# A change to a kernel

A Trainium2 kernel in raw Bass. Each change is traced through the code before it is run; then its result is given, and at the end why.

## The inputs

From the reference program:

~~~python
kernel_name = 'mk_metaformer_d1_conv_nchw256_r4_a75ec5'
_drawn_inputs = setup_inputs
def setup_inputs(seed: int=0):
    np.random.seed(seed)
    _w = jnp.asarray
    def _rec_inputs():
        import jax
        import jax.numpy as jnp
        _gk = jax.random.key(seed)
        x = 7.22e-05 + 1 * jax.random.normal(jax.random.fold_in(_gk, 1), (8, 64, 16, 16), jnp.float32)
        return x
    x = _rec_inputs()
    def _L0_conv_setup():
        import jax, jax.numpy as jnp
        import numpy as np
        key = jax.random.key(seed)
        ks = jax.random.split(key, 7)
        B, C, H, W = (8, 64, 16, 16)
        Ck, Cv, Co = (32, 32, 64)
        s = lambda fan_in: 1.0 / np.sqrt(fan_in)
        return {'x': jax.random.normal(ks[0], (B, C, H, W), dtype=jnp.float32), 'w_kq': jax.random.normal(ks[1], (Ck, C), dtype=jnp.float32) * s(C), 'b_kq': jax.random.normal(ks[2], (Ck,), dtype=jnp.float32) * s(C), 'w_v': jax.random.normal(ks[3], (Cv, C), dtype=jnp.float32) * s(C), 'b_v': jax.random.normal(ks[4], (Cv,), dtype=jnp.float32) * s(C), 'w_o': jax.random.normal(ks[5], (Co, Cv), dtype=jnp.float32) * s(Cv), 'b_o': jax.random.normal(ks[6], (Co,), dtype=jnp.float32) * s(Cv)}
    _L0_conv_all = _L0_conv_setup()
    _L0_conv_in = {k: v for k, v in _L0_conv_all.items() if k in ('w_kq', 'b_kq', 'w_v', 'b_v', 'w_o', 'b_o')}
    del _L0_conv_all
    def _L0_ffn_setup():
        import jax, jax.numpy as jnp
        import numpy as np
        N_EXPERTS = 8
        TOP_K = 2
        key = jax.random.key(seed)
        ks = jax.random.split(key, 5)
        B, T, C, E, H = (8, 512, 64, 8, 682)
        scale = 1.0 / np.sqrt(C)
        return {'x': jax.random.normal(ks[0], (B, T, C), dtype=jnp.float32), 'router_w': jax.random.normal(ks[1], (E, C), dtype=jnp.float32) * scale, 'w1': jax.random.normal(ks[2], (E, H, C), dtype=jnp.float32) * scale, 'w2': jax.random.normal(ks[3], (E, C, H), dtype=jnp.float32) * (1.0 / np.sqrt(H)), 'w3': jax.random.normal(ks[4], (E, H, C), dtype=jnp.float32) * scale}
    _L0_ffn_all = _L0_ffn_setup()
    _L0_ffn_in = {k: v for k, v in _L0_ffn_all.items() if k in ('router_w', 'w1', 'w2', 'w3')}
    del _L0_ffn_all
    return {'x': x, 'L0_conv_w_kq': _L0_conv_in['w_kq'], 'L0_conv_b_kq': _L0_conv_in['b_kq'], 'L0_conv_w_v': _L0_conv_in['w_v'], 'L0_conv_b_v': _L0_conv_in['b_v'], 'L0_conv_w_o': _L0_conv_in['w_o'], 'L0_conv_b_o': _L0_conv_in['b_o'], 'L0_ffn_router_w': _L0_ffn_in['router_w'], 'L0_ffn_w1': _L0_ffn_in['w1'], 'L0_ffn_w2': _L0_ffn_in['w2'], 'L0_ffn_w3': _L0_ffn_in['w3']}
def setup_inputs(seed=0):
    import zlib
    import numpy as np
    out = dict(_drawn_inputs(seed))
    spreads = {}
    factors = {'L0_conv_b_kq': 4.796}
    for name, (base, spread) in spreads.items():
        noise = np.random.default_rng([zlib.crc32(name.encode()), seed]).standard_normal(out[name].shape)
        drawn = base * np.exp(spread * noise) if base else spread * noise
        out[name] = jnp.asarray(drawn.astype(out[name].dtype))
    for name, factor in factors.items():
        out[name] = (out[name] * factor).astype(out[name].dtype)
    return out
~~~

## The kernel

This version passes the check below. Parts that the changes do not touch are left out, as marked.

~~~python
from contextlib import ExitStack
import concourse.bass as bass
from concourse import mybir
F32 = mybir.dt.float32
F32R = mybir.dt.float32r
BF16 = mybir.dt.bfloat16
I32 = mybir.dt.int32
U32 = mybir.dt.uint32
ALU = mybir.AluOpType
ACT = mybir.ActivationFunctionType
AX = mybir.AxisListType
B, C, N = 8, 64, 256
CK = 32
E, H = 8, 682
K_TOP = 2
P = 128
TILES = B * N // P
BLK = 512
NBLK = B * N // BLK
TPB = BLK // P
BPB = BLK // N
EPS = (1e-6, 1e-5)
SLOT = 256
HALVES = SLOT // P
CAP = B * N
NX = (K_TOP * CAP - 1) // SLOT
NT = E + NX
RW = C + 2
ID, GATE = C, C + 1
CHUNKS = -(-H // P)
HP = CHUNKS * P
WW = HP + CHUNKS * C
STEPS = CHUNKS // 2
PARK = K_TOP * CAP
YROWS = PARK + NT * SLOT
WSLOTS = 8
RING = 4
def metaformer(nc, x_tok, projections, value_output, b_o, experts, xs, ys, out):
    with ExitStack() as ctx:
        def sb(name, shape, dt=F32):
            return ctx.enter_context(nc.sbuf_tensor(name, shape, dt))
        def sem(name):
            return ctx.enter_context(nc.semaphore(name))
        bank = [ctx.enter_context(nc.psum_tensor(f"bank{i}", [P, BLK], F32)) for i in range(8)]
        ident = sb("ident", [P, P])
        neg_half = sb("neg_half", [P, TILES])
        ones_row = sb("ones_row", [1, P])
        before = sb("before", [P, P], BF16)
        ones = sb("ones", [P, P], BF16)
        order = sb("order", [P, E])
        base = sb("base", [P, E])
        steps256 = sb("steps256", [P, STEPS + 4])
# ... lines 53 to 63 left out
        x_sb = sb("x_sb", [P, TILES, C])
        x_bias = sb("x_bias", [P, TILES, C])
        t_sb = sb("t_sb", [P, TILES, C])
        xn = sb("xn", [P, TILES, 2, C])
        rows = sb("rows", [P, TILES, K_TOP, RW])
        parts = sb("parts", [P, 2, TILES, 6])
        moments = sb("moments", [P, 2, TILES, 2])
        variance = sb("variance", [P, 2, TILES])
        rstd = sb("rstd", [P, 2, TILES])
        x_hi = sb("x_hi", [P, NBLK, BLK], F32R)
        x_lo = sb("x_lo", [P, NBLK, BLK], F32R)
        t_cols = sb("t_cols", [C, 2, BLK])
        u_sb = sb("u_sb", [P, TILES, C + 1])
        neg_max = sb("neg_max", [P, B, 2])
        bias = sb("bias", [P, C])
        inv_sum = sb("inv_sum", [P, B, 2])
# ... lines 80 to 122 left out
        bk, bv = proj[:, CK + E:], vo[:, 3 * C:]
        x_loaded = [sem("x_loaded_first"), sem("x_loaded_rest")]
        consts_loaded = sem("consts_loaded")
        consts_made, ident_zeroed = sem("consts_made"), sem("ident_zeroed")
        ones_made, tables_made = sem("ones_made"), sem("tables_made")
        dve_step = sem("dve_step")
        dve_consts = sem("dve_consts")
        moments_ready = sem("moments_ready")
        variance_ready = sem("variance_ready")
        rstd_ready = sem("rstd_ready")
        xn_ready = sem("xn_ready")
        xT_done, x_hi_ready, x_lo_ready = sem("xT_done"), sem("x_hi_ready"), sem("x_lo_ready")
        kq_done, kq_hi_ready, kq_lo_ready = sem("kq_done"), sem("kq_hi_ready"), sem("kq_lo_ready")
        kq_stacked = [sem("kq_stacked_act"), sem("kq_stacked_dve")]
        u_done, u_copied = sem("u_done"), sem("u_copied")
        wu_done, bias_done, bias_added = sem("wu_done"), sem("bias_done"), sem("bias_added")
        bias_copied = sem("bias_copied")
# ... lines 140 to 149 left out
        t_cols_ready = sem("t_cols_ready")
        logits_done, logits_read = sem("logits_done"), sem("logits_read")
        taken_ready, carry_ready = sem("taken_ready"), sem("carry_ready")
        rank_done, rank_read = sem("rank_done"), sem("rank_read")
# ... lines 154 to 171 left out
        S_BANK, PT_BANK, O_BANK, U_BANK = bank[0:2], bank[2:4], bank[4], bank[5]
        T_BANK, K_BANK = bank[6], bank[7]
        H1_BANK, H3_BANK, Y_BANK, F_BANK = bank[0:3], bank[3:6], bank[6], bank[7]
        CONST_DMAS = 3
        PER_TILE = 16 * HALVES
        def tiles(k):
            return slice(TPB * k, TPB * (k + 1))
        block = ctx.enter_context(nc.Block())
        @block.sync
        def _(sp):
            own = (tiles(0), slice(TPB, TILES))
            sp.dma_start(x_sb[:, own[0], :], x_tok[:, own[0], :]).then_inc(x_loaded[0], 16)
            sp.dma_start(proj[:], projections).then_inc(consts_loaded, 16)
            sp.dma_start(vo[:], value_output).then_inc(consts_loaded, 16)
            sp.dma_start(bo[:], b_o).then_inc(consts_loaded, 16)
            sp.dma_start(x_sb[:, own[1], :], x_tok[:, own[1], :]).then_inc(x_loaded[1], 16)
            sp.wait_ge(zeros_made, 1)
            for q in range(NBLK):
                sp.dma_start(xs[E * CAP // NBLK * q:E * CAP // NBLK * (q + 1), :].rearrange("(p r) c -> p (r c)", p=P),
                             zeros[:]).then_inc(xs_cleared, 16)
            for e in range(E):
                sp.dma_start(weights[:, e, :], experts[e]).then_inc(w_loaded[e], 16)
            sp.wait_ge(dispatched, 16 * TILES * K_TOP)
            for i in range(E):
                sp.dma_start(x_in[:, i, :, :],
                             xs[CAP * i:CAP * i + SLOT, :].rearrange("(p h) c -> p h c", h=HALVES)
                             ).then_inc(x_in_loaded[i], 16)
            sp.wait_ge(table_ready, 1)
            for i in range(E, NT):
                s = i % WSLOTS
                e = sp.value_load(table[0:1, 0, i - E:i - E + 1], min_val=0, max_val=E - 1)
                r = sp.value_load(table[0:1, 1, i - E:i - E + 1], min_val=0, max_val=E * CAP - SLOT)
                sp.wait_ge(gated, i - WSLOTS + 1)
                sp.dma_start(x_in[:, s, :, :],
                             xs[bass.ds(r, SLOT), :].rearrange("(p h) c -> p h c", h=HALVES)
                             ).then_inc(x_in_loaded[s], 16)
                sp.wait_ge(hid_used, STEPS * (i - WSLOTS + 1))
                sp.dma_start(weights[:, s, :], experts[bass.ds(e, 1)].rearrange("o p c -> p (o c)")
                             ).then_inc(w_loaded[s], 16)
            for r in range(RING):
                sp.wait_ge(y_scattered[r], PER_TILE * len(range(r, NT, RING)))
            by_token = ys[0:PARK, :].rearrange("(p t k) c -> p t k c", t=TILES, k=K_TOP)
            for q in range(NBLK):
                sp.dma_start(y_in[:, tiles(q), :, :], by_token[:, tiles(q), :, :]).then_inc(y_loaded[q], 16)
            for q in range(NBLK):
                sp.wait_ge(result_ready, q + 1)
                for h in range(2):
                    sp.dma_start(out[:, BPB * q:BPB * (q + 1), P * h:P * (h + 1)],
                                 result[C * h:C * (h + 1), BPB * q:BPB * (q + 1), :]).then_inc(stored, 16)
            sp.wait_ge(stored, 16 * 2 * NBLK)
        @block.gpsimd
        def _(pool):
            nc.gpsimd.memset(ident[:], 0.0).then_inc(ident_zeroed, 1)
            nc.gpsimd.memset(neg_half[:], -0.5).then_inc(consts_made, 1)
            nc.gpsimd.memset(zeros[:], 0.0).then_inc(zeros_made, 1)
            pool.wait_ge(ident_zeroed, 1)
            nc.gpsimd.affine_select(out=ident[:], in_=ident[:], compare_op=ALU.not_equal, fill=1.0, base=0,
                                    pattern=[[-1, P]], channel_multiplier=1).then_inc(consts_made, 1)
            def inverse_deviation(norm, k):
                pool.wait_ge(moments_ready, NBLK * norm + k + 1)
                nc.gpsimd.tensor_scalar(variance[:, norm, tiles(k)], moments[:, norm, tiles(k), 1], EPS[norm], None,
                                        ALU.add).then_inc(variance_ready, 1)
                pool.wait_ge(variance_ready, NBLK * norm + k + 1)
                nc.gpsimd.tensor_tensor(rstd[:, norm, tiles(k)], variance[:, norm, tiles(k)], neg_half[:, tiles(k)],
                                        ALU.pow).then_inc(rstd_ready, 1)
            def count_up(dst, pattern, start, per_partition):
                nc.gpsimd.iota(dst, pattern=pattern, base=start, channel_multiplier=per_partition,
                               allow_small_or_imprecise_dtypes=True).then_inc(tables_made, 1)
            def scatter_rows(k):
                pool.wait_ge(pos_ready, k + 1)
                pool.wait_ge(gates_ready, k + 1)
                pool.wait_ge(tn_ready, k + 1)
                if k == 0:
                    pool.wait_ge(xs_cleared, 16 * NBLK)
                for t in range(TPB):
                    for c in range(K_TOP):
                        at = K_TOP * t + c
                        nc.gpsimd.indirect_dma_start(
                            xs, bass.IndirectOffsetOnAxis(ap=pos[:, k, at:at + 1], axis=0),
                            rows[:, TPB * k + t, c, :], None).then_inc(dispatched, 16)
            inverse_deviation(0, 0)
            inverse_deviation(0, 1)
            pool.wait_ge(bias_copied, 1)
            nc.gpsimd.tensor_tensor(x_bias[:], x_sb[:], bias[:].unsqueeze(1).to_broadcast([P, TILES, C]),
                                    ALU.add).then_inc(bias_added, 1)
            for k in range(2, NBLK):
                inverse_deviation(0, k)
            nc.gpsimd.memset(ones[:], 1.0).then_inc(ones_made, 1)
            nc.gpsimd.memset(upto[:], 1.0).then_inc(ones_made, 1)
            count_up(order[:], [[1, E]], 0, 0)
            count_up(carry[:, 0, :], [[CAP // P, E]], 0, 0)
            count_up(rows[:].bitcast(I32)[:, :, :, ID], [[K_TOP, TILES], [1, K_TOP]], 0, TILES * K_TOP)
            pool.wait_ge(ones_made, 2)
            nc.gpsimd.affine_select(out=before[:], in_=ones[:], compare_op=ALU.is_gt, fill=0.0, base=0,
                                    pattern=[[1, P]], channel_multiplier=-1).then_inc(tables_made, 1)
            count_up(base[:], [[CAP, E]], 0, 0)
            count_up(steps256[:], [[SLOT, STEPS + 4]], SLOT, 0)
            count_up(extra_no[:], [[1, NX]], 0, 0)
            count_up(extra_at[:], [[SLOT, NX]], SLOT, 0)
            count_up(slot_no[:], [[1, HALVES]], 0, HALVES)
            count_up(y_row[:], [[SLOT, NT], [1, HALVES]], PARK, HALVES)
            nc.gpsimd.affine_select(out=upto[:], in_=upto[:], compare_op=ALU.is_ge, fill=0.0, base=0,
                                    pattern=[[1, E], [-1, E]], channel_multiplier=0).then_inc(tables_made, 1)
            inverse_deviation(1, 0)
            inverse_deviation(1, 1)
            inverse_deviation(1, 2)
            scatter_rows(0)
            inverse_deviation(1, 3)
            for k in range(1, NBLK):
                scatter_rows(k)
            for i in range(NT):
                pool.wait_ge(gated, i + 1)
                pool.wait_ge(y_row_ready, i + 1)
                for h in range(HALVES):
                    nc.gpsimd.indirect_dma_start(
                        ys, bass.IndirectOffsetOnAxis(ap=y_row[:, i, h:h + 1], axis=0),
                        y_out[:, i % RING, h, :], None).then_inc(y_scattered[i % RING], 16)
        @block.scalar
        def _(act):
            def x_high(k):
                act.wait_ge(xT_done, k + 1)
                nc.scalar.copy(x_hi[:, k, :], T_BANK[:]).then_inc(x_hi_ready, 1)
            def kq_high(k):
                act.wait_ge(kq_done, k + 1)
                if k >= 2:
                    act.wait_ge(sim_done, BPB * (k - 1))
                nc.scalar.activation(kq_left[:, k % 2, :], K_BANK[:], ACT.Identity, bias=bk).then_inc(kq_hi_ready, 1)
            def kq_stack(k):
                act.wait_ge(kq_hi_ready, k + 1)
                for part in (slice(0, CK), slice(2 * CK, 3 * CK)):
                    nc.scalar.copy(kq_right[part, k % 2, :], kq_left[0:CK, k % 2, :]).then_inc(kq_stacked[0], 1)
            def u_copy(k):
                act.wait_ge(u_done, k + 1)
                nc.scalar.copy(u_sb[:, tiles(k), 0:C],
                               U_BANK[:, 0:TPB * C].rearrange("p (t c) -> p t c", c=C)).then_inc(u_copied, 1)
            def exponentials(b):
                act.wait_ge(max_ready, b + 1)
                if b >= 2:
                    act.wait_ge(probsT_done, b - 1)
                for i in range(2):
                    nc.scalar.activation(probs[:, b % 2, i, :], S_BANK[b % 2][:, N * i:N * (i + 1)], ACT.Exp,
                                         bias=neg_max[:, b, i:i + 1]).then_inc(probs_ready, 1)
            def probsT_copy(b):
                act.wait_ge(probsT_done, b + 1)
                if b >= 2:
                    act.wait_ge(attn_done, b - 1)
                nc.scalar.copy(probsT[:, b % 2, :, :], PT_BANK[b % 2][:]).then_inc(probsT_copied[1], 1)
            def t_copy(k):
                act.wait_ge(tnT_done, k + 1)
                if k >= 2:
                    act.wait_ge(logits_done, k - 1)
                nc.scalar.copy(t_cols[:, k % 2, :], T_BANK[0:C, :]).then_inc(t_cols_ready, 1)
            def gate_exponents(k):
                act.wait_ge(shifted, k + 1)
                nc.scalar.activation(expo[:, tiles(k), :], shift[:, tiles(k), :], ACT.Exp).then_inc(exponents, 1)
            x_high(0)
            act.wait_ge(consts_loaded, 16 * CONST_DMAS)
            kq_high(0)
            u_copy(0)
            kq_stack(0)
            exponentials(0)
            exponentials(1)
            x_high(1)
            probsT_copy(1)
            kq_high(1)
            u_copy(1)
            kq_stack(1)
            for k in range(NBLK):
                if k >= 1:
                    probsT_copy(BPB * k + 1)
                if k + 1 < NBLK:
                    exponentials(BPB * (k + 1))
                    exponentials(BPB * (k + 1) + 1)
                if k + 2 < NBLK:
                    x_high(k + 2)
                    kq_high(k + 2)
                    u_copy(k + 2)
                    kq_stack(k + 2)
                if k >= 2:
                    gate_exponents(k - 2)
                if k >= 1:
                    t_copy(k - 1)
            t_copy(NBLK - 1)
            gate_exponents(NBLK - 2)
            gate_exponents(NBLK - 1)
            def columns(i):
                act.wait_ge(x_turned, i + 1)
                if i >= 2:
                    act.wait_ge(h3_done, STEPS * (i - 1))
                nc.scalar.copy(x_cols[:, i % 2, :], F_BANK[:, 0:SLOT]).then_inc(x_cols_ready, 1)
            def silu(g):
                act.wait_ge(h1_done, g + 1)
                if g >= 3:
                    act.wait_ge(hid_done, g - 2)
                nc.scalar.activation(act_sb[:, g % 3, :], H1_BANK[g % 3][:], ACT.Silu).then_inc(silu_done, 1)
            def y_copy(i):
                act.wait_ge(hid_used, STEPS * (i + 1))
                if i >= 2:
                    act.wait_ge(y_turned, i - 1)
                nc.scalar.copy(y_cols[:, i % 2, :], Y_BANK[:, 0:P]).then_inc(y_copied, 1)
            columns(0)
# ... lines 373 to 381 left out
            for q in range(NBLK):
                act.wait_ge(result_turned, q + 1)
                nc.scalar.copy(result[:, BPB * q:BPB * (q + 1), :],
                               bank[q][:, 0:BPB * P].rearrange("p (b n) -> p b n", n=P)).then_inc(result_ready, 1)
        @block.vector
        def _(dve):
            steps = [0]
            def chain(ins):
                steps[0] += 1
                ins.then_inc(dve_step, 1)
                dve.wait_ge(dve_step, steps[0])
            def statistics(norm, k, src):
                for t in range(TPB * k, TPB * (k + 1)):
                    ins = nc.vector.bn_stats(parts[:, norm, t, :], src[:, t, :])
                chain(ins)
                for t in range(TPB * k, TPB * (k + 1)):
                    ins = nc.vector.bn_aggr(moments[:, norm, t, :], parts[:, norm, t, :])
                ins.then_inc(moments_ready, 1)
            def normalise_x(k):
                dve.wait_ge(rstd_ready, k + 1)
                for t in range(TPB * k, TPB * (k + 1)):
                    ins = nc.vector.tensor_scalar(xn[:, t, :, :], x_sb[:, t:t + 1, :].to_broadcast([P, 2, C]), moments[:, 0, t, 0:1],
                                                  rstd[:, 0, t:t + 1], ALU.subtract, ALU.mult)
                ins.then_inc(xn_ready, 1)
            def t_statistics(k):
                dve.wait_ge(t_ready, TPB * (k + 1))
                statistics(1, k, t_sb)
            def normalise_t(k):
                dve.wait_ge(rstd_ready, NBLK + k + 1)
                for t in range(TPB * k, TPB * (k + 1)):
                    ins = nc.vector.tensor_scalar(rows[:, t, :, 0:C], t_sb[:, t:t + 1, :].to_broadcast([P, K_TOP, C]),
                                                  moments[:, 1, t, 0:1], rstd[:, 1, t:t + 1],
                                                  ALU.subtract, ALU.mult)
                ins.then_inc(tn_ready, 1)
            def x_low(k):
                dve.wait_ge(x_hi_ready, k + 1)
                nc.vector.tensor_tensor(x_lo[:, k, :], T_BANK[:], x_hi[:, k, :].bitcast(F32),
                                        ALU.subtract).then_inc(x_lo_ready, 1)
            def kq_low(k):
                dve.wait_ge(kq_hi_ready, k + 1)
                if k >= 2:
                    dve.wait_ge(sim_done, BPB * (k - 1))
                low = kq_left[2 * CK:P, k % 2, :]
                nc.vector.scalar_tensor_tensor(out=low, in0=K_BANK[2 * CK:P, :], scalar=bk[2 * CK:P],
                                               in1=low.bitcast(F32), op0=ALU.add,
                                               op1=ALU.subtract).then_inc(kq_lo_ready, 1)
                dve.wait_ge(kq_lo_ready, k + 1)
                for part in (slice(CK, 2 * CK), slice(3 * CK, P)):
                    nc.vector.tensor_copy(kq_right[part, k % 2, :], kq_left[2 * CK:3 * CK, k % 2, :]
                                          ).then_inc(kq_stacked[1], 1)
            def row_max(b):
                dve.wait_ge(sim_done, b + 1)
                nc.vector.tensor_reduce(neg_max[:, b, :], S_BANK[b % 2][:].rearrange("p (i n) -> p i n", n=N),
                                        AX.X, ALU.max, negate=True).then_inc(max_ready, 1)
            def probsT_copy(b):
                dve.wait_ge(probsT_done, b + 1)
                if b >= 2:
                    dve.wait_ge(attn_done, b - 1)
                nc.vector.tensor_copy(probsT[:, b % 2, :, :], PT_BANK[b % 2][:].rearrange("p (j n) -> p j n", n=N)
                                      ).then_inc(probsT_copied[0], 1)
            def residual(b):
                at = (b % BPB) * 2 * (C + 1)
                o = O_BANK[:, at:at + 2 * (C + 1)].rearrange("p (i c) -> p i c", c=C + 1)
                dve.wait_ge(attn_done, BPB * (b // BPB + 1))
                if b == 0:
                    dve.wait_ge(bias_added, 1)
                nc.vector.reciprocal(inv_sum[:, b, :], o[:, :, C]).then_inc(sum_inverted, 1)
                dve.wait_ge(sum_inverted, b + 1)
                for i in range(2):
                    nc.vector.scalar_tensor_tensor(out=t_sb[:, 2 * b + i, :], in0=o[:, i, 0:C],
                                                   scalar=inv_sum[:, b, i:i + 1], in1=x_bias[:, 2 * b + i, :],
                                                   op0=ALU.mult, op1=ALU.add).then_inc(t_ready, 1)
            def choose(k):
                dve.wait_ge(logits_done, k + 1)
                if k == 0:
                    dve.wait_ge(tables_made, 11)
                logit = U_BANK[:, 0:TPB * E].rearrange("p (t e) -> p t e", e=E)
                for t in range(TPB):
                    ins = nc.vector.max(out=sorted8[:, TPB * k + t, :], in_=logit[:, t, :])
                chain(ins)
                for t in range(TPB):
                    ins = nc.vector.max_index(out=index8[:, t, :], in_max=sorted8[:, TPB * k + t, :],
                                              in_values=logit[:, t, :])
                ins.then_inc(logits_read, 1)
                nc.vector.tensor_tensor(shift[:, tiles(k), :], sorted8[:, tiles(k), :],
                                        sorted8[:, tiles(k), 0:1].to_broadcast([P, TPB, E]),
                                        ALU.subtract).then_inc(shifted, 1)
                dve.wait_ge(logits_read, k + 1)
                chain(nc.vector.tensor_tensor(chosen[:, tiles(k), :, :],
                                              order[:].unsqueeze(1).unsqueeze(1).to_broadcast([P, TPB, K_TOP, E]),
                                              index8[:, :, 0:K_TOP].unsqueeze(3).to_broadcast([P, TPB, K_TOP, E]),
                                              ALU.is_equal))
                nc.vector.tensor_tensor(taken[:, k, :, :], chosen[:, tiles(k), 0, :], chosen[:, tiles(k), 1, :],
                                        ALU.add).then_inc(taken_ready, 1)
                dve.wait_ge(taken_ready, k + 1)
                chain(nc.vector.tensor_reduce(in_block[:], taken[:, k, :, :].rearrange("p t e -> p e t"), AX.X, ALU.add))
                if k >= 1:
                    dve.wait_ge(carry_ready, k)
                nc.vector.tensor_tensor(carry[:, k + 1, :], carry[:, k, :], in_block[:], ALU.add
                                        ).then_inc(carry_ready, 1)
            def weigh(k):
                dve.wait_ge(exponents, k + 1)
                chain(nc.vector.tensor_reduce(total[:, tiles(k)], expo[:, tiles(k), :], AX.X, ALU.add))
                chain(nc.vector.scalar_tensor_tensor(out=share[:, tiles(k)], in0=total[:, tiles(k)], scalar=1e-9,
                                                     in1=expo[:, tiles(k), 1], op0=ALU.mult, op1=ALU.add))
                chain(nc.vector.tensor_tensor(share[:, tiles(k)], share[:, tiles(k)], expo[:, tiles(k), 0], ALU.add))
                chain(nc.vector.reciprocal(share[:, tiles(k)], share[:, tiles(k)]))
                nc.vector.tensor_tensor(rows[:, tiles(k), :, GATE], expo[:, tiles(k), 0:K_TOP],
                                        share[:, tiles(k)].unsqueeze(2).to_broadcast([P, TPB, K_TOP]),
                                        ALU.mult).then_inc(gates_ready, 1)
            def positions(k):
                dve.wait_ge(rank_done, k + 1)
                rank = K_BANK[:, 0:TPB * E].rearrange("p (t e) -> p t e", e=E)
                nc.vector.tensor_tensor(place[:], chosen[:, tiles(k), :, :],
                                        rank.unsqueeze(2).to_broadcast([P, TPB, K_TOP, E]),
                                        ALU.mult).then_inc(rank_read, 1)
                dve.wait_ge(rank_read, k + 1)
                with nc.allow_low_precision(reason="row numbers: whole and below 2^24"):
                    nc.vector.tensor_reduce(pos[:, k, :].rearrange("p (t c) -> p t c", c=K_TOP), place[:], AX.X,
                                            ALU.add).then_inc(pos_ready, 1)
            def occupancy(part):
                count = part.stop - part.start
                dims = [P, count, HALVES]
                chain(nc.vector.tensor_tensor(valid[:, part, :], limit[:, part].unsqueeze(2).to_broadcast(dims),
                                              slot_no[:].unsqueeze(1).to_broadcast(dims), ALU.is_gt))
                nc.vector.tensor_copy(keep[:, part, :], valid[:, part, :]
                                        ).then_inc(keep_ready, 1)
# ... lines 509 to 535 left out
                chain(nc.vector.scalar_tensor_tensor(out=row_at[:], in0=owner[:], scalar=float(CAP), in1=row_at[:],
                                                     op0=ALU.mult, op1=ALU.add))
                chain(nc.vector.tensor_copy(table[:, 0, :], owner[:]))
                nc.vector.tensor_scalar(table[:, 1, :], row_at[:], float(E * CAP - SLOT), None, ALU.min
                                        ).then_inc(table_ready, 1)
                occupancy(slice(E, NT))
            nc.vector.memset(ones_row[:], 1.0).then_inc(dve_consts, 1)
            nc.vector.memset(u_sb[:, :, C:C + 1], 1.0).then_inc(dve_consts, 1)
            dve.wait_ge(x_loaded[0], 16)
            statistics(0, 0, x_sb)
            dve.wait_ge(consts_loaded, 16 * CONST_DMAS)
            whole = proj[:, 0:CK].unsqueeze(1).to_broadcast([P, P // CK, CK])
            chain(nc.vector.tensor_copy(wk[:], whole))
            nc.vector.tensor_tensor(wk[C:P], whole[C:P], wk[C:P].bitcast(F32), ALU.subtract).then_inc(dve_consts, 1)
            normalise_x(0)
            dve.wait_ge(wu_done, 1)
            chain(nc.vector.tensor_copy(wu[:], bank[0][:, 0:C]))
            nc.vector.tensor_tensor(wu[C:P, :], bank[0][C:P, 0:C], wu[C:P, :].bitcast(F32),
                                    ALU.subtract).then_inc(dve_consts, 1)
            dve.wait_ge(bias_done, 1)
            nc.vector.tensor_copy(bias[:], bank[1][:, 0:C]).then_inc(bias_copied, 1)
            x_low(0)
            dve.wait_ge(x_loaded[1], 16)
            statistics(0, 1, x_sb)
            kq_low(0)
# ... lines 561 to 568 left out
            for k in range(NBLK):
                if k >= 1:
                    probsT_copy(BPB * k)
                if k + 1 < NBLK:
                    row_max(BPB * (k + 1))
                    row_max(BPB * (k + 1) + 1)
                if k == 0:
                    normalise_x(2)
                if k >= 1:
                    normalise_t(k - 1)
                if k + 2 < NBLK:
                    x_low(k + 2)
                residual(BPB * k)
                residual(BPB * k + 1)
                t_statistics(k)
                if k + 2 < NBLK:
                    kq_low(k + 2)
                if k + 3 < NBLK:
                    normalise_x(k + 3)
                if k >= 2:
                    weigh(k - 2)
                    positions(k - 2)
                if 1 <= k < NBLK - 1:
                    choose(k - 1)
            normalise_t(NBLK - 1)
            choose(NBLK - 2)
            weigh(NBLK - 2)
            positions(NBLK - 2)
            choose(NBLK - 1)
            weigh(NBLK - 1)
            positions(NBLK - 1)
            tile_table()
            def pair_up(i):
                slot = i % WSLOTS
# ... lines 603 to 637 left out
            for q in range(NBLK):
                dve.wait_ge(y_loaded[q], 16)
                nc.vector.tensor_tensor(total_y[:, tiles(q), :], y_in[:, tiles(q), 0, :], y_in[:, tiles(q), 1, :],
                                        ALU.add).then_inc(pair_added, 1)
                dve.wait_ge(pair_added, q + 1)
                nc.vector.tensor_tensor(total_y[:, tiles(q), :], total_y[:, tiles(q), :], t_sb[:, tiles(q), :],
                                        ALU.add).then_inc(summed, 1)
        @block.tensor
        def _(pe):
            def transpose_x(k):
                pe.wait_ge(xn_ready, k + 1)
                if k >= 1:
                    pe.wait_ge(x_lo_ready, k)
                for t in range(TPB):
                    ins = nc.tensor.transpose(T_BANK[:, P * t:P * (t + 1)], xn[:, TPB * k + t, :, :], ident[:])
                ins.then_inc(xT_done, 1)
            def key_query(k):
                pe.wait_ge(x_hi_ready, k + 1)
                if k >= 1:
                    pe.wait_ge(kq_lo_ready, k)
                nc.tensor.matmul(K_BANK[:], wk[:], x_hi[:, k, :], start=True, stop=False)
                pe.wait_ge(x_lo_ready, k + 1)
                nc.tensor.matmul(K_BANK[:], wk[:], x_lo[:, k, :], start=False, stop=True).then_inc(kq_done, 1)
            def value_out(k):
                if k >= 1:
                    pe.wait_ge(u_copied, k)
                for t in range(TPB):
                    for part, ends_ in ((x_hi, (True, False)), (x_lo, (False, True))):
                        ins = nc.tensor.matmul(U_BANK[:, C * t:C * (t + 1)], part[:, k, P * t:P * (t + 1)],
                                               wu[:], start=ends_[0], stop=ends_[1])
                ins.then_inc(u_done, 1)
            def similarity(b):
                k, i0 = b // BPB, N * (b % BPB)
                pe.wait_ge(kq_stacked[0], 2 * (k + 1))
                pe.wait_ge(kq_stacked[1], 2 * (k + 1))
                if b >= 2:
                    pe.wait_ge(probs_ready, 2 * (b - 1))
                for i in range(2):
                    ins = nc.tensor.matmul(S_BANK[b % 2][:, N * i:N * (i + 1)],
                                           kq_left[:, k % 2, i0 + P * i:i0 + P * (i + 1)],
                                           kq_right[:, k % 2, i0:i0 + N], start=True, stop=True)
                ins.then_inc(sim_done, 1)
            def transpose_probs(b):
                pe.wait_ge(probs_ready, 2 * (b + 1))
                if b >= 2:
                    pe.wait_ge(probsT_copied[b % 2], b // 2)
                for i in range(2):
                    for j in range(2):
                        ins = nc.tensor.transpose(PT_BANK[b % 2][:, N * j + P * i:N * j + P * (i + 1)],
                                                  probs[:, b % 2, i, P * j:P * (j + 1)], ident[:])
                ins.then_inc(probsT_done, 1)
            def attend(b):
                at = (b % BPB) * 2 * (C + 1)
                pe.wait_ge(probsT_copied[b % 2], b // 2 + 1)
                pe.wait_ge(u_copied, b // BPB + 1)
                if b >= 2:
                    pe.wait_ge(t_ready, TPB * (b // BPB))
                for i in range(2):
                    for j in range(2):
                        ins = nc.tensor.matmul(O_BANK[:, at + (C + 1) * i:at + (C + 1) * (i + 1)],
                                               probsT[:, b % 2, j, P * i:P * (i + 1)], u_sb[:, 2 * b + j, :],
                                               start=(j == 0), stop=(j == 1))
                ins.then_inc(attn_done, 1)
            def transpose_t(k):
                pe.wait_ge(tn_ready, k + 1)
                pe.wait_ge(x_lo_ready, NBLK)
                if k >= 1:
                    pe.wait_ge(t_cols_ready, k)
                for t in range(TPB):
                    ins = nc.tensor.transpose(T_BANK[0:C, P * t:P * (t + 1)], rows[:, TPB * k + t, 0, 0:C], ident[:])
                ins.then_inc(tnT_done, 1)
            def route(k):
                pe.wait_ge(t_cols_ready, k + 1)
                pe.wait_ge(u_copied, NBLK)
                if k >= 1:
                    pe.wait_ge(logits_read, k)
                for t in range(TPB):
                    ins = nc.tensor.matmul(U_BANK[:, E * t:E * (t + 1)], t_cols[:, k % 2, P * t:P * (t + 1)],
                                           proj[0:C, CK:CK + E], start=True, stop=True)
                ins.then_inc(logits_done, 1)
            def rank(k):
                pe.wait_ge(taken_ready, k + 1)
                pe.wait_ge(tables_made, 11)
                pe.wait_ge(kq_lo_ready, NBLK)
                if k >= 1:
                    pe.wait_ge(rank_read, k)
                    pe.wait_ge(carry_ready, k)
                nc.tensor.matmul(K_BANK[:, 0:TPB * E], before[:], taken[:, k, :, :], start=True, stop=False)
                for t in range(TPB - 1):
                    nc.tensor.matmul(K_BANK[:, E * (t + 1):TPB * E], ones[:],
                                     taken[:, k, t:t + 1, :].to_broadcast([P, TPB - 1 - t, E]),
                                     start=False, stop=False)
                nc.tensor.matmul(K_BANK[:, 0:TPB * E], ones[:], carry[:, k:k + 1, :].to_broadcast([P, TPB, E]),
                                 start=False, stop=True).then_inc(rank_done, 1)
            pe.wait_ge(consts_loaded, 16 * CONST_DMAS)
            pe.wait_ge(consts_made, 2)
            pe.wait_ge(dve_consts, 2)
            nc.tensor.matmul(bank[0][:, 0:C], wv, wo, start=True, stop=True).then_inc(wu_done, 1)
            nc.tensor.matmul(bank[1][:, 0:C], bv.to_broadcast([CK, P]), wo, start=True, stop=False)
            nc.tensor.matmul(bank[1][:, 0:C], ones_row[:], bo[:], start=False, stop=True).then_inc(bias_done, 1)
            transpose_x(0)
            pe.wait_ge(dve_consts, 4)
            key_query(0)
            value_out(0)
# ... lines 742 to 747 left out
            key_query(1)
            value_out(1)
            for k in range(NBLK):
                if k >= 1:
                    transpose_probs(BPB * k)
                    transpose_probs(BPB * k + 1)
                if k + 1 < NBLK:
                    similarity(BPB * (k + 1))
                    similarity(BPB * (k + 1) + 1)
                attend(BPB * k)
                if k + 2 < NBLK:
                    transpose_x(k + 2)
                attend(BPB * k + 1)
                if k + 2 < NBLK:
                    key_query(k + 2)
                    value_out(k + 2)
                if k >= 1:
                    transpose_t(k - 1)
                if k >= 2:
                    rank(k - 2)
                if k >= 1:
                    route(k - 1)
            transpose_t(NBLK - 1)
            rank(NBLK - 2)
            route(NBLK - 1)
            rank(NBLK - 1)
            pe.wait_ge(logits_read, NBLK)
            pe.wait_ge(carry_ready, NBLK)
            nc.tensor.matmul(U_BANK[:, 0:E], ones[:], carry[:, NBLK, :], start=True, stop=True).then_inc(counted, 1)
            def turn_x(i):
                pe.wait_ge(x_paired, i + 1)
                if i == 0:
                    pe.wait_ge(rank_read, NBLK)
                if i >= 3:
                    pe.wait_ge(gated, i - 2)
# ... lines 783 to 847 left out
def kernel(**inputs):
# ... lines 849 to 858 left out
    arrays = {
        "x_tok": a["x"].reshape(B, C, N // P, P).transpose(3, 0, 2, 1).reshape(P, TILES, C),
        "projections": np.concatenate([np.tile(a["L0_conv_w_kq"].T, (2, 1)), np.tile(a["L0_ffn_router_w"].T, (2, 1)),
                                       np.tile(a["L0_conv_b_kq"], P // CK)[:, None]], axis=1),
# ... lines 863 to 869 left out
    args = [nc.dram_tensor(k, v.shape, F32, kind="ExternalInput").ap() for k, v in arrays.items()]
    out = nc.dram_tensor("out", (B, C, N), F32, kind="ExternalOutput").ap()
    xs = nc.dram_tensor("xs", (E * CAP, RW), F32).ap()
    ys = nc.dram_tensor("ys", (YROWS, C), F32).ap()
# ... lines 874 to 877 left out
~~~

## The check

Each version is built for the chip and then run in the instruction-level simulator with its race detector on. The run must end, and the outputs must be finite and agree with the reference within bounds. A version can fail by a data race, a semaphore race, a deadlock, NaN or inf, wrong values, a read of memory that it has not written, or a refusal by the build. The simulator fills memory that was never written with NaN and refuses most reads of bytes that still belong to an earlier tile.

## Change 1, to the kernel above

~~~diff
--- before.py
+++ after.py
@@ -43,7 +43,6 @@
             return ctx.enter_context(nc.semaphore(name))
         bank = [ctx.enter_context(nc.psum_tensor(f"bank{i}", [P, BLK], F32)) for i in range(8)]
         ident = sb("ident", [P, P])
-        neg_half = sb("neg_half", [P, TILES])
         ones_row = sb("ones_row", [1, P])
         before = sb("before", [P, P], BF16)
         ones = sb("ones", [P, P], BF16)
@@ -68,8 +67,9 @@
         rows = sb("rows", [P, TILES, K_TOP, RW])
         parts = sb("parts", [P, 2, TILES, 6])
         moments = sb("moments", [P, 2, TILES, 2])
-        variance = sb("variance", [P, 2, TILES])
         rstd = sb("rstd", [P, 2, TILES])
+        log_var = sb("log_var", [P, 2, TILES])
+        eps = sb("eps", [P, 2])
         x_hi = sb("x_hi", [P, NBLK, BLK], F32R)
         x_lo = sb("x_lo", [P, NBLK, BLK], F32R)
         t_cols = sb("t_cols", [C, 2, BLK])
@@ -126,10 +126,10 @@
         consts_made, ident_zeroed = sem("consts_made"), sem("ident_zeroed")
         ones_made, tables_made = sem("ones_made"), sem("tables_made")
         dve_step = sem("dve_step")
-        dve_consts = sem("dve_consts")
-        moments_ready = sem("moments_ready")
-        variance_ready = sem("variance_ready")
-        rstd_ready = sem("rstd_ready")
+        dve_consts, eps_made = sem("dve_consts"), sem("eps_made")
+        moments_ready = [sem("moments_x_ready"), sem("moments_t_ready")]
+        log_ready = [sem("log_x_ready"), sem("log_t_ready")]
+        rstd_ready = [sem("rstd_x_ready"), sem("rstd_t_ready")]
         xn_ready = sem("xn_ready")
         xT_done, x_hi_ready, x_lo_ready = sem("xT_done"), sem("x_hi_ready"), sem("x_lo_ready")
         kq_done, kq_hi_ready, kq_lo_ready = sem("kq_done"), sem("kq_hi_ready"), sem("kq_lo_ready")
@@ -222,18 +222,10 @@
         @block.gpsimd
         def _(pool):
             nc.gpsimd.memset(ident[:], 0.0).then_inc(ident_zeroed, 1)
-            nc.gpsimd.memset(neg_half[:], -0.5).then_inc(consts_made, 1)
             nc.gpsimd.memset(zeros[:], 0.0).then_inc(zeros_made, 1)
             pool.wait_ge(ident_zeroed, 1)
             nc.gpsimd.affine_select(out=ident[:], in_=ident[:], compare_op=ALU.not_equal, fill=1.0, base=0,
                                     pattern=[[-1, P]], channel_multiplier=1).then_inc(consts_made, 1)
-            def inverse_deviation(norm, k):
-                pool.wait_ge(moments_ready, NBLK * norm + k + 1)
-                nc.gpsimd.tensor_scalar(variance[:, norm, tiles(k)], moments[:, norm, tiles(k), 1], EPS[norm], None,
-                                        ALU.add).then_inc(variance_ready, 1)
-                pool.wait_ge(variance_ready, NBLK * norm + k + 1)
-                nc.gpsimd.tensor_tensor(rstd[:, norm, tiles(k)], variance[:, norm, tiles(k)], neg_half[:, tiles(k)],
-                                        ALU.pow).then_inc(rstd_ready, 1)
             def count_up(dst, pattern, start, per_partition):
                 nc.gpsimd.iota(dst, pattern=pattern, base=start, channel_multiplier=per_partition,
                                allow_small_or_imprecise_dtypes=True).then_inc(tables_made, 1)
@@ -249,13 +241,11 @@
                         nc.gpsimd.indirect_dma_start(
                             xs, bass.IndirectOffsetOnAxis(ap=pos[:, k, at:at + 1], axis=0),
                             rows[:, TPB * k + t, c, :], None).then_inc(dispatched, 16)
-            inverse_deviation(0, 0)
-            inverse_deviation(0, 1)
+            pool.wait_ge(x_loaded[0], 16)
+            pool.wait_ge(x_loaded[1], 16)
             pool.wait_ge(bias_copied, 1)
             nc.gpsimd.tensor_tensor(x_bias[:], x_sb[:], bias[:].unsqueeze(1).to_broadcast([P, TILES, C]),
                                     ALU.add).then_inc(bias_added, 1)
-            for k in range(2, NBLK):
-                inverse_deviation(0, k)
             nc.gpsimd.memset(ones[:], 1.0).then_inc(ones_made, 1)
             nc.gpsimd.memset(upto[:], 1.0).then_inc(ones_made, 1)
             count_up(order[:], [[1, E]], 0, 0)
@@ -272,12 +262,7 @@
             count_up(y_row[:], [[SLOT, NT], [1, HALVES]], PARK, HALVES)
             nc.gpsimd.affine_select(out=upto[:], in_=upto[:], compare_op=ALU.is_ge, fill=0.0, base=0,
                                     pattern=[[1, E], [-1, E]], channel_multiplier=0).then_inc(tables_made, 1)
-            inverse_deviation(1, 0)
-            inverse_deviation(1, 1)
-            inverse_deviation(1, 2)
-            scatter_rows(0)
-            inverse_deviation(1, 3)
-            for k in range(1, NBLK):
+            for k in range(NBLK):
                 scatter_rows(k)
             for i in range(NT):
                 pool.wait_ge(gated, i + 1)
@@ -288,6 +273,15 @@
                         y_out[:, i % RING, h, :], None).then_inc(y_scattered[i % RING], 16)
         @block.scalar
         def _(act):
+            def inverse_deviation(norm, k):
+                act.wait_ge(moments_ready[norm], k + 1)
+                if k == 0:
+                    act.wait_ge(eps_made, 2)
+                nc.scalar.activation(log_var[:, norm, tiles(k)], moments[:, norm, tiles(k), 1], ACT.Ln,
+                                     bias=eps[:, norm:norm + 1]).then_inc(log_ready[norm], 1)
+                act.wait_ge(log_ready[norm], k + 1)
+                nc.scalar.activation(rstd[:, norm, tiles(k)], log_var[:, norm, tiles(k)], ACT.Exp,
+                                     scale=-0.5).then_inc(rstd_ready[norm], 1)
             def x_high(k):
                 act.wait_ge(xT_done, k + 1)
                 nc.scalar.copy(x_hi[:, k, :], T_BANK[:]).then_inc(x_hi_ready, 1)
@@ -324,11 +318,14 @@
             def gate_exponents(k):
                 act.wait_ge(shifted, k + 1)
                 nc.scalar.activation(expo[:, tiles(k), :], shift[:, tiles(k), :], ACT.Exp).then_inc(exponents, 1)
+            nc.scalar.preload_act_table_set("natural_log_exp_and_others")
+            inverse_deviation(0, 0)
             x_high(0)
             act.wait_ge(consts_loaded, 16 * CONST_DMAS)
             kq_high(0)
             u_copy(0)
             kq_stack(0)
+            inverse_deviation(0, 1)
             exponentials(0)
             exponentials(1)
             x_high(1)
@@ -336,9 +333,12 @@
             kq_high(1)
             u_copy(1)
             kq_stack(1)
+            inverse_deviation(0, 2)
+            inverse_deviation(0, 3)
             for k in range(NBLK):
                 if k >= 1:
                     probsT_copy(BPB * k + 1)
+                    t_copy(k - 1)
                 if k + 1 < NBLK:
                     exponentials(BPB * (k + 1))
                     exponentials(BPB * (k + 1) + 1)
@@ -347,13 +347,12 @@
                     kq_high(k + 2)
                     u_copy(k + 2)
                     kq_stack(k + 2)
-                if k >= 2:
-                    gate_exponents(k - 2)
-                if k >= 1:
-                    t_copy(k - 1)
+                inverse_deviation(1, k)
+                if k >= 1:
+                    gate_exponents(k - 1)
             t_copy(NBLK - 1)
-            gate_exponents(NBLK - 2)
             gate_exponents(NBLK - 1)
+            nc.scalar.preload_act_table(ACT.Silu)
             def columns(i):
                 act.wait_ge(x_turned, i + 1)
                 if i >= 2:
@@ -396,9 +395,9 @@
                 chain(ins)
                 for t in range(TPB * k, TPB * (k + 1)):
                     ins = nc.vector.bn_aggr(moments[:, norm, t, :], parts[:, norm, t, :])
-                ins.then_inc(moments_ready, 1)
+                ins.then_inc(moments_ready[norm], 1)
             def normalise_x(k):
-                dve.wait_ge(rstd_ready, k + 1)
+                dve.wait_ge(rstd_ready[0], k + 1)
                 for t in range(TPB * k, TPB * (k + 1)):
                     ins = nc.vector.tensor_scalar(xn[:, t, :, :], x_sb[:, t:t + 1, :].to_broadcast([P, 2, C]), moments[:, 0, t, 0:1],
                                                   rstd[:, 0, t:t + 1], ALU.subtract, ALU.mult)
@@ -407,7 +406,7 @@
                 dve.wait_ge(t_ready, TPB * (k + 1))
                 statistics(1, k, t_sb)
             def normalise_t(k):
-                dve.wait_ge(rstd_ready, NBLK + k + 1)
+                dve.wait_ge(rstd_ready[1], k + 1)
                 for t in range(TPB * k, TPB * (k + 1)):
                     ins = nc.vector.tensor_scalar(rows[:, t, :, 0:C], t_sb[:, t:t + 1, :].to_broadcast([P, K_TOP, C]),
                                                   moments[:, 1, t, 0:1], rstd[:, 1, t:t + 1],
@@ -539,6 +538,8 @@
                 nc.vector.tensor_scalar(table[:, 1, :], row_at[:], float(E * CAP - SLOT), None, ALU.min
                                         ).then_inc(table_ready, 1)
                 occupancy(slice(E, NT))
+            for norm in range(2):
+                nc.vector.memset(eps[:, norm:norm + 1], EPS[norm]).then_inc(eps_made, 1)
             nc.vector.memset(ones_row[:], 1.0).then_inc(dve_consts, 1)
             nc.vector.memset(u_sb[:, :, C:C + 1], 1.0).then_inc(dve_consts, 1)
             dve.wait_ge(x_loaded[0], 16)
@@ -572,28 +573,24 @@
                 if k + 1 < NBLK:
                     row_max(BPB * (k + 1))
                     row_max(BPB * (k + 1) + 1)
+                if k >= 1:
+                    choose(k - 1)
                 if k == 0:
                     normalise_x(2)
-                if k >= 1:
-                    normalise_t(k - 1)
                 if k + 2 < NBLK:
                     x_low(k + 2)
                 residual(BPB * k)
                 residual(BPB * k + 1)
-                t_statistics(k)
+                if k >= 1:
+                    positions(k - 1)
                 if k + 2 < NBLK:
                     kq_low(k + 2)
                 if k + 3 < NBLK:
                     normalise_x(k + 3)
-                if k >= 2:
-                    weigh(k - 2)
-                    positions(k - 2)
-                if 1 <= k < NBLK - 1:
-                    choose(k - 1)
-            normalise_t(NBLK - 1)
-            choose(NBLK - 2)
-            weigh(NBLK - 2)
-            positions(NBLK - 2)
+                t_statistics(k)
+                normalise_t(k)
+                if k >= 1:
+                    weigh(k - 1)
             choose(NBLK - 1)
             weigh(NBLK - 1)
             positions(NBLK - 1)
@@ -648,6 +645,8 @@
                 pe.wait_ge(xn_ready, k + 1)
                 if k >= 1:
                     pe.wait_ge(x_lo_ready, k)
+                if k >= 3:
+                    pe.wait_ge(t_cols_ready, k - 2)
                 for t in range(TPB):
                     ins = nc.tensor.transpose(T_BANK[:, P * t:P * (t + 1)], xn[:, TPB * k + t, :, :], ident[:])
                 ins.then_inc(xT_done, 1)
@@ -655,12 +654,16 @@
                 pe.wait_ge(x_hi_ready, k + 1)
                 if k >= 1:
                     pe.wait_ge(kq_lo_ready, k)
+                if k >= 3:
+                    pe.wait_ge(rank_read, k - 2)
                 nc.tensor.matmul(K_BANK[:], wk[:], x_hi[:, k, :], start=True, stop=False)
                 pe.wait_ge(x_lo_ready, k + 1)
                 nc.tensor.matmul(K_BANK[:], wk[:], x_lo[:, k, :], start=False, stop=True).then_inc(kq_done, 1)
             def value_out(k):
                 if k >= 1:
                     pe.wait_ge(u_copied, k)
+                if k >= 3:
+                    pe.wait_ge(logits_read, k - 2)
                 for t in range(TPB):
                     for part, ends_ in ((x_hi, (True, False)), (x_lo, (False, True))):
                         ins = nc.tensor.matmul(U_BANK[:, C * t:C * (t + 1)], part[:, k, P * t:P * (t + 1)],
@@ -700,7 +703,7 @@
                 ins.then_inc(attn_done, 1)
             def transpose_t(k):
                 pe.wait_ge(tn_ready, k + 1)
-                pe.wait_ge(x_lo_ready, NBLK)
+                pe.wait_ge(x_lo_ready, min(k + 3, NBLK))
                 if k >= 1:
                     pe.wait_ge(t_cols_ready, k)
                 for t in range(TPB):
@@ -708,7 +711,7 @@
                 ins.then_inc(tnT_done, 1)
             def route(k):
                 pe.wait_ge(t_cols_ready, k + 1)
-                pe.wait_ge(u_copied, NBLK)
+                pe.wait_ge(u_copied, min(k + 3, NBLK))
                 if k >= 1:
                     pe.wait_ge(logits_read, k)
                 for t in range(TPB):
@@ -718,7 +721,7 @@
             def rank(k):
                 pe.wait_ge(taken_ready, k + 1)
                 pe.wait_ge(tables_made, 11)
-                pe.wait_ge(kq_lo_ready, NBLK)
+                pe.wait_ge(kq_lo_ready, min(k + 3, NBLK))
                 if k >= 1:
                     pe.wait_ge(rank_read, k)
                     pe.wait_ge(carry_ready, k)
@@ -730,7 +733,7 @@
                 nc.tensor.matmul(K_BANK[:, 0:TPB * E], ones[:], carry[:, k:k + 1, :].to_broadcast([P, TPB, E]),
                                  start=False, stop=True).then_inc(rank_done, 1)
             pe.wait_ge(consts_loaded, 16 * CONST_DMAS)
-            pe.wait_ge(consts_made, 2)
+            pe.wait_ge(consts_made, 1)
             pe.wait_ge(dve_consts, 2)
             nc.tensor.matmul(bank[0][:, 0:C], wv, wo, start=True, stop=True).then_inc(wu_done, 1)
             nc.tensor.matmul(bank[1][:, 0:C], bv.to_broadcast([CK, P]), wo, start=True, stop=False)
@@ -751,24 +754,23 @@
                 if k >= 1:
                     transpose_probs(BPB * k)
                     transpose_probs(BPB * k + 1)
+                if k >= 1:
+                    transpose_t(k - 1)
                 if k + 1 < NBLK:
                     similarity(BPB * (k + 1))
                     similarity(BPB * (k + 1) + 1)
+                if k >= 1:
+                    route(k - 1)
                 attend(BPB * k)
                 if k + 2 < NBLK:
                     transpose_x(k + 2)
                 attend(BPB * k + 1)
+                if k >= 1:
+                    rank(k - 1)
                 if k + 2 < NBLK:
                     key_query(k + 2)
                     value_out(k + 2)
-                if k >= 1:
-                    transpose_t(k - 1)
-                if k >= 2:
-                    rank(k - 2)
-                if k >= 1:
-                    route(k - 1)
             transpose_t(NBLK - 1)
-            rank(NBLK - 2)
             route(NBLK - 1)
             rank(NBLK - 1)
             pe.wait_ge(logits_read, NBLK)
~~~

### Trace

1. The hunks, in order.
 - Buffers: `neg_half` and `variance` go; `log_var` [P,2,16] and `eps` [P,2] come.
 - Semaphores: `moments_ready` and `rstd_ready` become lists by norm; `log_ready` and `eps_made` are new; `variance_ready` goes.
 - Pool: `inverse_deviation` and the `neg_half` memset leave; two `x_loaded` waits arrive before `x_bias`; the scatter loop is plain.
 - ScalarE: `inverse_deviation` by Ln and Exp, two table preloads, `t_copy` and `gate_exponents` earlier.
 - VectorE: `eps` memsets; `choose`, `positions`, `weigh`, `t_statistics`, `normalise_t` reordered.
 - TensorE: `transpose_x`, `key_query`, `value_out` gain waits for k>=3; `transpose_t`, `route`, `rank` wait for `min(k + 3, NBLK)`; `consts_made` falls to 1; loop reordered.

2. Space. `neg_half` 64 B and `variance` 128 B leave per partition; `log_var` 128 B and `eps` 8 B enter. The tensors' own sizes shrink by 56 B.

3. `consts_made`. Its increments were the `neg_half` memset and the `ident` affine_select. Only the second remains, after `pool.wait_ge(ident_zeroed, 1)`, so a wait for 1 means that ident is complete.

4. `x_bias` reads all of `x_sb` and `bias`. Did the removed `moments_ready` waits order the loads? They did, through the VectorE statistics. Both `x_loaded[0]` and `x_loaded[1]` are now waited for at 16 each, each with a single DMA, and `bias_copied` still precedes the add.

5. New ScalarE operands. `moments[:, norm, tiles(k), 1]` is [128,4], step 2, in SBUF; the bias `eps[:, norm:norm + 1]` is [128,1]. VectorE memsets both columns, each incrementing `eps_made`; the wait for 2 at k == 0 needs both. Exp reads `log_var` only after `log_ready[norm]` reaches k+1. `exp(-0.5*ln(var+eps))` equals the old power. The Trainium skill's ScalarE page states that `natural_log_exp_and_others` holds both functions, with cheap fillers in every set, and that the back end puts a load before any activation needing one. Exp error of some 1e-5 scales one token's whole row alike, so a second-norm error does not by itself reorder the logits.

6. Prologue. ScalarE's `inverse_deviation(0, 1)` needs `moments_ready[0]` at 2. VectorE issues `statistics(0, 1, x_sb)` after `x_low(0)`, which needs only `x_high(0)`, earlier on ScalarE. `kq_low(0)` needs `kq_high(0)`, also earlier. Lines 561 to 568 (VectorE) and 742 to 747 (TensorE) are left out and untouched; the statistics of blocks 2 and 3 are presumably there and are not guessed at further.

7. Loop k=0, for a cycle. TensorE: sim(2), sim(3), attend(0), transpose_x(2), attend(1), key_query(2), value_out(2). VectorE: row_max(2), row_max(3), normalise_x(2) with `rstd_ready[0]`>=3, which ScalarE supplies before its loop, x_low(2), residual(0), residual(1), kq_low(2), normalise_x(3), t_statistics(0), normalise_t(0). ScalarE: exponentials 2 and 3, block-2 copies, inverse_deviation(1,0). That last needs `moments_ready[1]`=1, after kq_low(2), which needs the earlier kq_high(2). All advance.

8. Loop k=1. TensorE: transpose_probs(2), transpose_probs(3), transpose_t(0) with `tn_ready` 1 and `x_lo_ready` 3, sim(4), sim(5), route(0), attend(2), transpose_x(3), attend(3), rank(0), key_query(3), value_out(3). ScalarE gives t_copy(0) after probsT_copy(3), so route(0) has `t_cols_ready` 1. VectorE's choose(0) follows row_max(5), whose similarity precedes route. rank(0) needs `taken_ready` 1 and `tables_made` 11. VectorE then meets x_low(3) and residual(2), residual(3); their transpose_x(3) and attend(3) stand before rank(0). positions(0) gives `rank_read` 1, which key_query(3) needs; value_out(3) needs `logits_read` 1, already given. ScalarE reaches inverse_deviation(1,1) after kq_stack(3); t_statistics(1) follows kq_low(3). gate_exponents(0) follows, and weigh(0) comes after normalise_t(1). No cycle.

9. Loop k=2: transpose_t(1) has `x_lo_ready` 4, route(1) `u_copied` 4, rank(1) `kq_lo_ready` 4, all from k=1. attend(4) needs `t_ready` 8, from residual(3). k=3: t_copy(2) needs `tnT_done` 3 and `logits_done` 1; inverse_deviation(1,3) follows residual(7). Tail: transpose_t(3), t_copy(3), route(3), choose(3), gate_exponents(3), weigh(3); rank(3) needs only choose(3). It drains.

10. PSUM sharing now interleaves. T_BANK: transpose_t(0) waits `x_lo_ready` 3, and x_low follows x_high, so both block-2 readers are done. transpose_x(3) waits `t_cols_ready` 1, after t_copy(0). transpose_t(1) waits `x_lo_ready` 4. U_BANK: route(0) waits `u_copied` 3, value_out(3) `logits_read` 1, route(1) `u_copied` 4. Is `logits_read` late enough? It sits on the last `max_index`; `shift` reads `sorted8`, not the bank. K_BANK: rank(0) waits `kq_lo_ready` 3, key_query(3) `rank_read` 1, rank(1) `kq_lo_ready` 4. Each engine change on these banks has a completion semaphore between. `start=True` clears bits, but no other accumulation is open there; TensorE order keeps each group whole.

11. Lost orderings from Pool. Formerly normalise_t(0) waited on a Pool increment issued after the iotas. Now VectorE may write `rows[:, t, :, 0:C]` while the iota writes column ID = 64. Columns 0..63 and 64 are different 4-byte words, so no byte is shared. GATE = 65 is written by weigh, after choose(0) has waited for `tables_made` 11. The same wait covers `order` and `carry[:, 0, :]`. `tables_made` still has eleven increments: eight named count_ups besides `before`, `upto` and the rows column.

12. Dispatch reads ID, GATE, 0:C and `pos` after `pos_ready`, `gates_ready` and `tn_ready`; the iota is ordered through `tables_made` into choose and then positions. positions(k) before weigh(k) changes nothing, since all three are awaited.

13. Reused VectorE scratch. `index8`, `in_block` and `place` are rewritten a block later, and the chains between wait on VectorE's own increments; strict FIFO, as the Trainium skill's PSUM page states for VectorE, keeps the old read ahead. `t_cols` slot 0 is rewritten by t_copy(2) only after `logits_done` 1.

14. Later phase. The bodies of down, gate, kernel, multiply, pair_up, tile_table, turn_x, turn_y and up are partly or wholly left out; turn_x's printed entry wait, `rank_read` at NBLK, and the printed increment of `counted` keep their totals. Silu comes after gate_exponents(3), following its preload.

15. Weighing: no cycle, no unguarded bank and no missing writer appears. The riskiest new access is transpose_x(3) over T_BANK after t_copy(0), closed by `pe.wait_ge(t_cols_ready, k - 2)`. Remaining doubt lies in the preload calls' acceptance and the now unordered but disjoint `rows` columns. The forecast is a pass.

Verdict before the run: it passes the check (chance of passing: 84 in 100).

### Result

The version passed the check.

## Why change 1 passed

A near version failed with a data race:

~~~text
RaceCondition: Single-core race (core 0)
READ(x_sb) without proper synchronization with prior op WRITE(x_sb) that updates x_loaded_rest to 16, but this READ only waited on x_loaded_rest >= 0. The prior op is SDMA packets on HWDGE queue of SP (qSPDynamicHW) engines 0,1,2,3,4,5,6,7,8,9,10,11,12,13,14,15 (#4 on engine 0).
Prior Instruction I-56 :  SP DMACopy out=[dt.float32@x_sb_set+256:[[1024, 128], [1, 768]]] in=[dt.float32@x_tok_set+256:[[1024, 128], [1, 768]]] queue=qSPDynamicHW mode=Copy oob_is_err=True cce_op=AluOpType.bypass single_packet=False ant_dge_precooked=True  update:S[x_loaded_rest]+=16
[cut]
~~~

From that version to this one:

~~~diff
--- before.py
+++ after.py
@@ -242,4 +242,6 @@
                             xs, bass.IndirectOffsetOnAxis(ap=pos[:, k, at:at + 1], axis=0),
                             rows[:, TPB * k + t, c, :], None).then_inc(dispatched, 16)
+            pool.wait_ge(x_loaded[0], 16)
+            pool.wait_ge(x_loaded[1], 16)
             pool.wait_ge(bias_copied, 1)
             nc.gpsimd.tensor_tensor(x_bias[:], x_sb[:], bias[:].unsqueeze(1).to_broadcast([P, TILES, C]),
@@ -317,4 +319,5 @@
                 act.wait_ge(shifted, k + 1)
                 nc.scalar.activation(expo[:, tiles(k), :], shift[:, tiles(k), :], ACT.Exp).then_inc(exponents, 1)
+            nc.scalar.preload_act_table_set("natural_log_exp_and_others")
             inverse_deviation(0, 0)
             x_high(0)
@@ -350,4 +353,5 @@
             t_copy(NBLK - 1)
             gate_exponents(NBLK - 1)
+            nc.scalar.preload_act_table(ACT.Silu)
             def columns(i):
                 act.wait_ge(x_turned, i + 1)
~~~

The change removes `inverse_deviation(0, 0)` and `inverse_deviation(0, 1)` from the Pool queue. Their waits on `moments_ready` had put Pool behind VectorE's `statistics`, which follow `dve.wait_ge(x_loaded[0], 16)` and `dve.wait_ge(x_loaded[1], 16)`. So in the old kernel Pool reached the `x_bias` add only after both loads of `x_sb`.

After the change Pool's only other wait there is `bias_copied`. VectorE issues that copy after waiting for `x_loaded[0]` but before `dve.wait_ge(x_loaded[1], 16)`, so it orders the first load and not the second. The add reads all of `x_sb`. The line that keeps it right is `pool.wait_ge(x_loaded[1], 16)`.

The near version lacks both Pool waits. Its message names a READ of `x_sb` that "only waited on x_loaded_rest >= 0", against the SP DMA I-56, which updates `x_loaded_rest` by 16. The reader's instruction is cut off; it is likely the Pool add into `x_bias`, since the restored waits stand directly before it. The rule comes from the message and the code: a read needs a wait, direct or through another engine, that covers the DMA's completion. The Trainium skill's DMA page agrees that only the full 16 means the data has landed.

The two preload lines have no bearing on this race.

On a chip. No chip run of this version is shown, and a pass in the simulator leaves that open.

The trace in hindsight. The forecast was right. Step 4 decided it: it asked what the removed `moments_ready` waits had ordered and closed it with both `x_loaded` waits at 16. Step 15 instead ranked `transpose_x(3)` over T_BANK as riskiest; the near version's run shows a break at the `x_sb` read.

Step 10's claim that no other accumulation is open holds for T_BANK, U_BANK and K_BANK in the printed code.

Step 6 rested on left-out lines 561 to 568 and 742 to 747 and presumed the statistics of blocks 2 and 3; step 14 rested on partly left-out bodies. The pass settles, for the checker, the preload calls' acceptance and the disjoint `rows` columns.

To carry over. When a block of instructions is moved off an engine, list the waits that went with it and check, for each later read on that engine, that a remaining wait still covers every DMA into the bytes read, a split load's second part included.
